# A change to a kernel

A Trainium2 kernel in Tile. Each change is traced through the code before it is run; then its result is given, and at the end why.

## The inputs

From the reference program:

~~~python
kernel_name = 'mk_gnn_ffn_d2_gnn_r16_4c6610'
~~~

The reference program's inputs, by name, type and shape:

~~~text
x: float32 [3125, 256]
src: int32 [103125]
dst: int32 [103125]
L0_gnn_W1: float32 [256, 256]
L0_gnn_al1: float32 [256]
L0_gnn_ar1: float32 [256]
L0_gnn_b1: float32 [256]
L0_gnn_W2: float32 [256, 256]
L0_gnn_al2: float32 [256]
L0_gnn_ar2: float32 [256]
L0_gnn_b2: float32 [256]
L0_gnn_W3: float32 [256, 256]
L0_gnn_al3: float32 [256]
L0_gnn_ar3: float32 [256]
L0_gnn_b3: float32 [256]
L0_ffn_gate_w: float32 [256, 16]
L0_ffn_gate_b: float32 [16]
L0_ffn_w1: float32 [16, 256, 512]
L0_ffn_w2: float32 [16, 256, 512]
L0_ffn_w3: float32 [16, 512, 256]
L1_gnn_W: float32 [256, 256]
L1_gnn_M: float32 [256, 256]
L1_ffn_W1: float32 [256, 1024]
L1_ffn_b1: float32 [1024]
L1_ffn_Wg: float32 [1024, 8]
L1_ffn_bg: float32 [8]
L1_ffn_Wd: float32 [8, 1024, 256]
L1_ffn_bd: float32 [8, 256]
~~~

## The kernel

This version passes the check below. Parts that the changes do not touch are left out, as marked.

~~~python
from contextlib import ExitStack
import math
import concourse.bass as bass
import concourse.tile as tile
from concourse import mybir
from concourse.bass import ds
from concourse.masks import make_identity
from concourse._compat import with_exitstack
F32 = mybir.dt.float32
F16 = mybir.dt.float16
BF16 = mybir.dt.bfloat16
I32 = mybir.dt.int32
# ... lines 13 to 15 left out
OP = mybir.AluOpType
# ... lines 17 to 19 left out
P = 128
N = 3125
NT = 25
LAST = N - (NT - 1) * P
NP = NT * P
D = 256
KD = D // P
# ... lines 27 to 34 left out
NX0, HID0 = 16, 512
NX1, HID1 = 8, 1024
EPS = 1e-5
CHUNK = 512
# ... lines 39 to 41 left out
    return bass.AP(tensor=ap.tensor, offset=ap.offset, ap=[[0, P], [1, n]])
def build_adjacency(tc, src, dst, ident, ct, neg):
    nc = tc.nc
    with tc.tile_pool(name="edges", bufs=1) as ep, \
# ... lines 46 to 52 left out
        nc.gpsimd.iota(iota_s, pattern=[[1, P]], base=0, channel_multiplier=0,
                       allow_small_or_imprecise_dtypes=True)
        iota_k = ep.tile([P, NT * W], F16, name="iota_k")
        nc.gpsimd.iota(iota_k, pattern=[[1, NT * W]], base=1, channel_multiplier=0,
                       allow_small_or_imprecise_dtypes=True)
# ... lines 58 to 60 left out
        with tc.tile_pool(name="eps", bufs=2, space=PSUM) as pp:
# ... lines 62 to 119 left out
             tc.tile_pool(name="acc", bufs=1, space=PSUM) as ap_, \
# ... lines 121 to 129 left out
                    acc = ap_.tile([P, 4, 512], F32, name="acc")
# ... lines 131 to 178 left out
        mv = one.tile([P, NT, 2], F32, name="mv")
        for t in range(NT):
            st = wp.tile([P, 6], F32, name="st")
            nc.vector.bn_stats(st, x[:, t])
            nc.vector.bn_aggr(mv[:, t], st)
        rstd = one.tile([P, NT], F32, name="rstd")
# ... lines 185 to 194 left out
    ps = pp.tile([P, D], F32, name="ps_m")
# ... lines 196 to 199 left out
    for j, to in enumerate((el, er)):
# ... lines 201 to 206 left out
    at = wp.tile([P, n, e], F32, name="fm_at")
    nc.vector.tensor_tensor(at, p, m[:, :, None].to_broadcast([P, n, e]), op=OP.is_equal)
    places = iota[:, None, :].to_broadcast([P, n, e])
    nc.vector.tensor_tensor(at, at, places, op=OP.mult)
# ... lines 211 to 280 left out
                    acc = op_.tile([P, D + 1], F32, name="acc")
# ... lines 282 to 304 left out
                    yT = wp.tile([P, KD, P], F32, name="yT")
# ... lines 306 to 342 left out
                a = ep.tile([P, KD, HID0], F32, name="w1")
                nc.sync.dma_start(a, w1[e].rearrange("(k p) h -> p k h", p=P))
                b = ep.tile([P, KD, HID0], F32, name="w2")
                nc.scalar.dma_start(b, w2[e].rearrange("(k p) h -> p k h", p=P))
                o = ep.tile([P, nh, D], F32, name="w3")
                nc.sync.dma_start(o, w3[e].rearrange("(k p) f -> p k f", p=P))
                for c, n in CHUNKS:
                    hid = hp.tile([P, nh, CHUNK], F32, name="hid")
# ... lines 351 to 390 left out
    nh = HID1 // P
# ... lines 392 to 404 left out
    row = cp.tile([nh, P], F32, name="t_b1r")
# ... lines 406 to 408 left out
        ps = pp.tile([P, nh], F32, name="ps_b1")
# ... lines 410 to 414 left out
    a, b1, g, gb, d, db, ones = weights
    nh = HID1 // P
# ... lines 417 to 430 left out
            pz = pg.tile([P, CHUNK // P, NX1], F32, name="ps_z")
# ... lines 432 to 452 left out
CAP0 = 512
EACH = 3
# ... lines 455 to 460 left out
ROW0 = D + 2
# ... lines 462 to 466 left out
    before = cp.tile([P, P], BF16, name="before")
    nc.gpsimd.memset(before, 1.0)
    nc.gpsimd.affine_select(before, before, pattern=[[1, P]], compare_op=OP.is_gt, fill=0.0, base=0,
                            channel_multiplier=-1)
    every = cp.tile([P, P], BF16, name="every")
    nc.gpsimd.memset(every, 1.0)
    return before, every
def table(nc, pool, behind, func):
    one = pool.tile([P, 1], F32, name="table")
    nc.scalar.activation(one, behind[:, 0:1], func, scale=0.0, bias=1.0)
def keep_warm(nc, ps, held, rows, times):
    for _ in range(times):
        nc.tensor.matmul(ps, held, rows, start=True, stop=True)
def independent(tc, group, made):
    tc.declare_no_dep(made.ins, group=group, reason="rows of different tokens")
    tc.add_to_no_dep_group(group, made.ins)
class Router:
    def __init__(self, tc, cp, ident, eps, iota, count, rows, sums, gate_w, gate_b, table):
        nc = self.nc = tc.nc
        self.table = table
        self.tc, self.ident, self.eps, self.iota, self.rows, self.sums = tc, ident, eps, iota, rows, sums
        self.before, self.every = count
# ... lines 489 to 501 left out
        nc.vector.tensor_scalar(self.off, self.real, -float(NX0 * NP), float(NX0 * NP), op0=OP.mult, op1=OP.add)
        self.pre = cp.tile([P, NT + 1, NX0], BF16, name="pre0")
        nc.gpsimd.memset(self.pre[:, 0], 0.0)
# ... lines 505 to 514 stand in the diff
        rstd = wp.tile([P, 2, n], F32, name="g_rstd")
        own = []
# ... lines 517 to 534 stand in the diff
                for k in range(KD):
                    nc.tensor.transpose(ps[:, k], row[:, k * P:(k + 1) * P], self.ident)
                xT = wp.tile([P, KD, P], F32, name="g_xT")
                nc.scalar.copy(xT, ps)
# ... lines 539 to 552 stand in the diff
            nc.vector.tensor_tensor(wt[:, 1], m2, wt[:, 0], op=OP.mult)
            sel = wp.tile([P, n, NX0], BF16, name="g_sel")
# ... lines 555 to 565 stand in the diff
            for j, hot in enumerate((hot1, hot2)):
                nc.vector.tensor_tensor(hot, hot, place, op=OP.mult)
# ... lines 568 to 570 left out
            for i, t in enumerate(tiles):
                other = rp.tile([P, ROW0], F32, name="row2")
                nc.scalar.copy(other[:, :D], own[i][:, :D])
                for j, row in enumerate((own[i], other)):
                    nc.gpsimd.tensor_copy(row[:, D:D + 1], self.node[:, t:t + 1])
                    nc.gpsimd.tensor_copy(row[:, D + 1:], wt[:, j, i:i + 1])
# ... lines 577 to 589 stand in the diff
        own = cp.tile([1, NX0], F32, name="more_own")
        nc.vector.tensor_scalar(own, total, float(EACH * P + SHARE), None, op0=OP.is_gt)
        nc.vector.scalar_tensor_tensor(end[:, 0, NX0:], total, float(EACH * P), own, op0=OP.is_gt, op1=OP.add)
# ... lines 593 to 595 left out
        table = self.table
        nc.vector.tensor_scalar(table[:, 2, 0:1], end[:, 4, 2 * NX0 - 1:], float(2 * BETWEEN), None, op0=OP.is_gt)
        slot = cp.tile([1, SUBS], F32, name="more_slot")
        nc.gpsimd.iota(slot, pattern=[[1, SUBS]], base=0, channel_multiplier=0, allow_small_or_imprecise_dtypes=True)
        last = cp.tile([1, SUBS], F32, name="more_last")
        nc.gpsimd.iota(last, pattern=[[0, SUBS // 2], [SHARE, 2]], base=NX0 * NP, channel_multiplier=0,
                       allow_small_or_imprecise_dtypes=True)
# ... lines 603 to 605 left out
        expert = cp.tile([1, SUBS], F32, name="more_expert")
# ... lines 607 to 610 left out
        nc.vector.tensor_reduce(skip, done, AX.X, OP.add)
        nc.vector.tensor_tensor(slot, slot, skip, op=OP.subtract)
# ... lines 613 to 618 stand in the diff
    nq = EACH
    with tc.tile_pool(name="rw", bufs=3) as ep, tc.tile_pool(name="rx", bufs=2) as xp, \
         tc.tile_pool(name="rs", bufs=2) as sp, tc.tile_pool(name="ry", bufs=3) as yp, \
         tc.tile_pool(name="rm", bufs=1) as mp, tc.tile_pool(name="rw3", bufs=2) as op_, \
         tc.tile_pool(name="rpt", bufs=2, space=PSUM) as tp, \
         tc.tile_pool(name="rp1", bufs=2, space=PSUM) as pp, \
# ... lines 625 to 631 stand in the diff
            for k in range(KD):
                ps = tp.tile([P, EACH * P], F32, name="ps_x")
                for q in range(nq):
                    nc.tensor.transpose(ps[:, q * P:(q + 1) * P], xs[:, q, k * P:(k + 1) * P], ident)
                nc.scalar.copy(xsT[:, k], ps)
            return xs, xsT
        def fetch(e, behind):
# ... lines 639 to 648 stand in the diff
            return a, b, o
        def first(xsT, a, b):
            hid = xp.tile([P, nh, EACH * P], F32, name="hid")
            for j in range(nh):
                p1 = pp.tile([P, EACH * P], F32, name="ps_h1")
                p2 = pp.tile([P, EACH * P], F32, name="ps_h2")
                for ps, w in ((p1, a), (p2, b)):
                    for k in range(KD):
                        nc.tensor.matmul(ps, w[:, k, j * P:(j + 1) * P], xsT[:, k], start=(k == 0),
                                         stop=(k == KD - 1))
                s = sp.tile([P, EACH * P], F32, name="silu")
                nc.scalar.activation(s, p1, AF.Silu)
                nc.vector.tensor_tensor(hid[:, j], s, p2, op=OP.mult)
            return hid, s
        def second(e, xs, hid, o, between=None):
            who = xp.tile([P, nq], I32, name="who")
            nc.gpsimd.tensor_copy(who, xs[:, :, D])
            for q in range(nq):
                if q == nq - 1 and between:
                    between()
                ps = po.tile([P, D], F32, name="ps_o")
                for j in range(nh):
                    nc.tensor.matmul(ps, hid[:, j, q * P:(q + 1) * P], o[:, j], start=(j == 0),
                                     stop=(j == nh - 1))
                y = yp.tile([P, D], F32, name="y")
                nc.vector.tensor_scalar(y, ps, xs[:, q, D + 1:D + 2], None, op0=OP.mult)
                independent(tc, f"sums{e}", nc.gpsimd.indirect_dma_start(
                    out=sums[:, :], out_offset=bass.IndirectOffsetOnAxis(ap=who[:, q:q + 1], axis=0),
                    in_=y, in_offset=None, bounds_check=NP + CAP0 - 1, oob_is_err=True, compute_op=OP.add))
# ... lines 678 to 697 left out
            ps = tp.tile([P, KD, P], F32, name="ps_x")
# ... lines 699 to 712 left out
            ps = tp.tile([P, nh, P], F32, name="ps_x")
# ... lines 714 to 718 left out
        def second_more(slot, xs, hid, own):
# ... lines 720 to 723 left out
            for half, *_ in own:
                y = yp.tile([P, D], F32, name="y")
                nc.vector.tensor_scalar(y[:SHARE], ps[half], xs[half, D + 1:D + 2], None, op0=OP.mult)
                who = yp.tile([P, 1], I32, name="who1")
                nc.gpsimd.tensor_copy(who[:SHARE], xs[half, D:D + 1])
# ... lines 729 to 739 stand in the diff
            more = [first_more((e - 3) // 2)] if e % 2 and 0 <= e - 3 < 2 * BETWEEN else []
            if e + 1 < NX0:
                turned = turn(e + 1)
# ... lines 743 to 745 left out
        keep_warm(nc, po.tile([P, D], F32, name="ps_o"), ident, hid[:, nh - 1, :D], 16)
# ... lines 747 to 757 left out
def routed_top1(tc, x, xnT, ident, iota, count, weights, rows, out, over):
    nc = tc.nc
    before, every = count
    (a, b1, (g, fold), gb), (d, bd) = weights
    nh = HID1 // P
    with tc.tile_pool(name="u1", bufs=1) as cp:
        first = cp.tile([P, NX1], F32, name="first")
        nc.gpsimd.iota(first, pattern=[[NP, NX1]], base=0, channel_multiplier=0,
                       allow_small_or_imprecise_dtypes=True)
        node = cp.tile([P, NT], F32, name="node")
        nc.gpsimd.iota(node, pattern=[[P, NT]], base=0, channel_multiplier=1,
                       allow_small_or_imprecise_dtypes=True)
# ... lines 770 to 775 left out
        pre = cp.tile([P, NT + 1, NX1], BF16, name="pre")
        nc.vector.memset(pre[:, 0], 0.0)
        table = cp.tile([1, 2, SLOTS], I32, name="table")
        warm = cp.tile([P, P], F32, name="warm")
        nc.gpsimd.memset(warm, 0.0)
        rest = cp.tile([1, 1], I32, name="rest")
# ... lines 782 to 806 left out
                ps = pg.tile([P, CHUNK // P, NX1], F32, name="ps_z")
# ... lines 808 to 813 left out
                sel = wp.tile([P, nt, NX1], BF16, name="sel")
# ... lines 815 to 825 left out
                to = wp.tile([P, nt], I32, name="to")
# ... lines 827 to 833 left out
                    row = rp.tile([P, ROW1], F32, name="row")
# ... lines 835 to 886 left out
                who = sp.tile([P, 1], I32, name="who")
# ... lines 888 to 912 left out
        def pools(stack, bufs):
            return [stack.enter_context(tc.tile_pool(name=name, bufs=b, **kw)) for name, b, kw in (
# ... lines 915 to 918 left out
        more = nc.values_load(rest[0:1, 0:1], min_val=0, max_val=1, skip_runtime_bounds_check_because="0 or 1")
        with tc.If(more > 0), ExitStack() as stack:
            slots(range(USUAL, SLOTS), pools(stack, 2))
PAIR = 2 * P
GROUPS = [(c, min(PAIR, N - c)) for c in range(0, N, PAIR)]
LIMIT = 60.0
# ... lines 925 to 930 stand in the diff
SOME = 6
ROW = D + 2
APART = 2
FEW = 2 * APART
# ... lines 935 to 937 left out
BATCH_OF = 4
BATCHES_OF = [(t, k, min(BATCH_OF, n - k)) for t, n in SLOTS_OF for k in range(0, n, BATCH_OF)]
RING = 5
# ... lines 941 to 947 left out
def attention_weights(tc, cp, one, layers, i, behind=None):
    nc = tc.nc
    w, al, ar, b = layers[i]
    we = cp.tile([P, KD, D + 2], F32, name="we")
    at = cp.tile([P, 2, D], F32, name="wa")
    bt = cp.tile([P, D], F32, name="wb")
    if behind is not None:
        for to in (we[:, 0], at[:, 0], at[:, 1], bt):
# ... lines 956 to 959 left out
    def products(behind=None):
# ... lines 961 to 972 left out
def block(big, d=D):
    return big.tile([P, NT * ROW], F32, name="big")[:, :NT * d].rearrange("p (t d) -> p t d", d=d)
class Sources:
    def __init__(self, tc, big, small):
        self.nc = tc.nc
        self.h = block(big, ROW)
        self.rho = self.h[:, :, D + 1]
        self.lr = small.tile([P, 2, NT], F32, name="lr")
        for to in (self.h[:, NT - 1], self.lr[:, :, NT - 1]):
            self.nc.gpsimd.memset(to, 0.0)
    def put(self, pp, t, r, xTs, w, at=()):
        self.keep(t, r, self.multiply(pp, r, xTs, w, at))
    def multiply(self, pp, r, xTs, w, at=()):
        nc, pss = self.nc, []
        for i, xT in enumerate(xTs):
            ps = at[i] if i < len(at) else pp.tile([P, D + 2], F32, name="ps_m")
# ... lines 989 to 992 left out
    def keep(self, t, r, pss):
        nc, n = self.nc, len(pss)
        for i, ps in enumerate(pss):
            nc.vector.tensor_scalar(self.lr[:r, :, t + i], ps[:r, D:], -HELD, HELD, op0=OP.max, op1=OP.min)
        nc.scalar.activation(self.h[:r, t:t + n, D], self.lr[:r, 0, t:t + n], AF.Exp, scale=0.2)
# ... lines 998 to 1004 stand in the diff
        top = cp.tile([P, 4], F32, name="top")
        x = block(big)
        with tc.tile_pool(name="dp", bufs=6) as pmp, tc.tile_pool(name="ds", bufs=2) as sp, \
             tc.tile_pool(name="dpa", bufs=2, space=PSUM) as ap_, \
             tc.tile_pool(name="dpm", bufs=2, space=PSUM) as pp:
            first = ExitStack()
# ... lines 1011 to 1013 left out
            we, bt, products = attention_weights(tc, wl, cp, layers, 0)
# ... lines 1015 to 1025 left out
            mv = small.tile([P, NT, 2], F32, name="mv")
            rstd = small.tile([P, 2, NT], F32, name="rstd")
            def statistics(t0, n):
                for t in range(t0, t0 + n):
                    st = sp.tile([P, 6], F32, name="st")
# ... lines 1031 to 1038 left out
            turned = ap_.tile([P, 2, CHUNK], F32, name="acc")
            made = ap_.tile([P, 2, CHUNK], F32, name="acc")
# ... lines 1041 to 1043 left out
            def turn(a):
                c, n = GROUPS[a]
                xTs = []
                for j, q in enumerate(range(0, n, P)):
                    t, r = (c + q) // P, min(P, n - q)
                    xn = sp.tile([P, D], F32, name=f"y{j}")
                    (nc.gpsimd if j else nc.vector).tensor_scalar(xn, x[:, t], mv[:, t, 0:1], rstd[:, 0, t:t + 1],
                                                                  op0=OP.subtract, op1=OP.mult)
                    to = turned[:, a % 2, j * D:(j + 1) * D]
                    for k in range(KD):
                        nc.tensor.transpose(to[:, k * P:(k + 1) * P], xn[:, k * P:(k + 1) * P], ident)
                    xT = sp.tile([P, KD, P], F32, name=f"yT{j}")
                    nc.scalar.copy(xT, to.rearrange("p (k r) -> p k r", k=KD))
                    xTs.append(xT[:, :, :r])
                return xTs
# ... lines 1059 to 1064 left out
            for a, (c, n) in enumerate(GROUPS):
# ... lines 1066 to 1070 left out
                if 2 * a == EARLY - 2:
                    spreads(EARLY, NT - EARLY)
                    locator.finish(0, pp, mv[:, NT - 1, 0:1])
                later = turn(a + 1) if a + 1 < len(GROUPS) else None
                now.put(pp, c // P, min(P, n), xTs, we, [made[:, a % 2, :D + 2]])
# ... lines 1076 to 1083 stand in the diff
                                        ident)
                tau = sp.tile([P, PAIR], F32, name="tau")
                nc.scalar.activation(tau[:, :n], ps[:, :n], AF.Exp, scale=-0.8)
                return tau
            def onward_steps(at, y, t, r, name, nxt, w, save):
                held = {}
                def turn():
                    ps = pp.tile([P, KD, P], F32, name="ps_m")
                    for k in range(KD):
                        nc.tensor.transpose(ps[:, k, :r], y()[:r, k * P:(k + 1) * P], ident[:r, :r])
                    yT = held["yT"] = sp.tile([P, KD, P], F32, name=name)
                    nc.scalar.activation(yT[:, :, :r], ps[:, :, :r], AF.Relu)
# ... lines 1096 to 1106 left out
            later = []
            tau_next = None
# ... lines 1109 to 1111 left out
            for i in range(3):
                last = i == 2
                bt_i = bt
                if last:
                    wp = third.enter_context(tc.tile_pool(name="ro", bufs=2))
# ... lines 1117 to 1124 stand in the diff
                    we_n, bt, products = attention_weights(tc, wl, cp, layers, i + 1, now.rho[:, NT - 1:])
                    products()
                apart_now, now_apart = i == 1, []
                if apart_now:
                    hold = ExitStack()
                    hp = hold.enter_context(tc.tile_pool(name="hp", bufs=1))
                    raws[0] = hp
                    hq = hold.enter_context(tc.tile_pool(name="hq", bufs=1, space=PSUM))
                    def finished(t, acc, b=bt_i, nxt=nxt, w=we_n):
# ... lines 1134 to 1137 left out
                        soon.extend(onward_steps(now_step[0] + 1, lambda: acc, t, P, "yT1", nxt, w, None))
                    now_apart += apart.events(finished)
# ... lines 1140 to 1153 stand in the diff
                        for q, t, r in tiles:
                            xi = sp.tile([P, D], F32, name=f"y{q // P}")
                            nc.sync.dma_start(xi[:r], x_in[t * P:t * P + r])
                            nc.gpsimd.tensor_tensor(xi[:r], xi[:r], bt_i[:r], op=OP.add)
                            rest.append(xi)
# ... lines 1159 to 1168 stand in the diff
                            locator.find(FIND.index((a, s)) + 1, kp, tau[:, 0:1])
                        later.sort(key=lambda e: e[0])
                        while later and later[0][0] <= s:
# ... lines 1172 to 1182 left out
                        else:
                            of = (s + FEW) % NT if last and a == 0 else s
                            pm = pmp.tile([P, PAIR], F32, name="pm")
                            nc.vector.scalar_tensor_tensor(pm[:, :n], tau[:, :n], now.rho[:, of:of + 1],
                                                           edges[:, of, :n], op0=OP.max, op1=OP.mult)
# ... lines 1188 to 1193 stand in the diff
                            prepare[a, s]()
                        if apart_now and (a, s) == (APART, BEGIN):
                            apart.begin(hp, hq, pp, now.lr)
# ... lines 1197 to 1203 left out
                        if s == 2 and fills:
                            for e in empties:
                                nc.gpsimd.tensor_scalar(e, tau[:, 0:1], 0.0, None, op0=OP.mult)
                        if s % 8 == 2 and fills:
                            fills.pop(0)()
# ... lines 1209 to 1215 stand in the diff
                        if r0 <= P // 2:
                            both = sp.tile([P, D], F32, name="y1")
                            nc.scalar.copy(both[:r0], acc[P // 2:P // 2 + r0, 0, :D])
                            nc.scalar.copy(col[:r0, 1:], acc[P // 2:P // 2 + r0, 0, D:D + 1])
                            nc.vector.tensor_tensor(both[:r0], acc[:r0, 0, :D], both[:r0], op=OP.add)
                            nc.vector.tensor_tensor(col[:r0, 1:], weight, col[:r0, 1:], op=OP.add)
                            weight, acc = col[:r0, 1:], both[:, None]
                        nc.vector.tensor_scalar(col[:r0, :nt], weight, 1e-30, None, op0=OP.max)
# ... lines 1224 to 1230 stand in the diff
                                to, add = y[:r], b[:r]
# ... lines 1232 to 1242 stand in the diff
                            for k in range(KD):
                                nc.tensor.transpose(ps[:, k, :r], rest[j][:r, k * P:(k + 1) * P], ident[:r, :r])
                            yT = sp.tile([P, KD, P], F32, name=f"yT{j}")
# ... lines 1246 to 1263 left out
                if apart_now:
                    hold.close()
                nc.vector.tensor_reduce(top[:, i:i + 1], now.lr, AX.XY, OP.max, apply_absolute_value=True)
# ... lines 1267 to 1272 stand in the diff
            most = cp.tile([4, 1], F32, name="most")
            nc.vector.tensor_reduce(most, ps, AX.X, OP.max)
            ps = pp.tile([1, 4], F32, name="ps_m")
# ... lines 1276 to 1282 stand in the diff
        st = wp.tile([P, 6], F32, name="n_st")
        nc.vector.bn_stats(st, x[:, t0 + i])
        nc.vector.bn_aggr(mv[:, i], st)
    rstd = wp.tile([P, n], F32, name="n_rstd")
# ... lines 1287 to 1291 left out
        ps = pp.tile([P, KD, P], F32, name="ps_n")
# ... lines 1293 to 1295 left out
def dense_sum(tc, x, xnT, counts, ws, wm, ident, eps, total):
    nc = tc.nc
    with tc.tile_pool(name="s1", bufs=1) as cp, tc.tile_pool(name="sb", bufs=4) as bp, \
         tc.tile_pool(name="sy", bufs=2) as yp, \
         tc.tile_pool(name="spm", bufs=2, space=PSUM) as mp, tc.tile_pool(name="spo", bufs=2, space=PSUM) as po, \
         tc.tile_pool(name="spt", bufs=2, space=PSUM) as tp:
        seen = cp.tile([P, NT * len(GROUPS)], F32, name="seen")
        msg = cp.tile([P, NT, 2, D], F32R, name="msg")
        for t0, n in PIECES:
            normalised(nc, yp, tp, x, t0, n, xnT, ident, eps)
            for t in range(t0, t0 + n):
                ps = mp.tile([P, D], F32, name="ps_m")
# ... lines 1308 to 1311 left out
        later = []
# ... lines 1313 to 1316 left out
            acc = po.tile([P, 2, 2, D], F32, name="acc")
# ... lines 1318 to 1338 left out
        row = cp.tile([P, 1], F32, name="seen_row")
# ... lines 1340 to 1342 left out
        ps = mp.tile([1, 1], F32, name="ps_m")
        nc.tensor.matmul(ps, row, ones, start=True, stop=True)
# ... lines 1345 to 1348 left out
def hidden_weights(nc, cp, w1, b1, wg, bg, behind):
    nh = HID1 // P
    a = cp.tile([P, KD, HID1], F32, name="t_w1")
    nc.gpsimd.tensor_copy(a[:, 0, 0:1], behind)
    nc.sync.dma_start(a, w1.rearrange("(k p) f -> p k f", p=P))
    g = cp.tile([P, nh, QUAD], F32, name="t_wg")
    nc.gpsimd.memset(g, 0.0)
    nc.gpsimd.tensor_copy(g[:, 0, 0:1], behind)
    nc.sync.dma_start(g[:, :, :NX1], wg.rearrange("(k p) e -> p k e", p=P))
    gb = cp.tile([P, NX1], F32, name="t_bg")
    nc.gpsimd.tensor_copy(gb[:, 0:1], behind)
    nc.sync.dma_start(gb, spread(bg, NX1))
    fold = cp.tile([P, NX1], F32, name="t_fold")
    nc.gpsimd.memset(fold, 0.0)
    for q in range(0, P, QUAD):
        nc.gpsimd.affine_select(fold, fold, pattern=[[-1, NX1]], compare_op=OP.not_equal, fill=1.0, base=-q,
                                channel_multiplier=1)
    col = cp.tile([P, nh], F32, name="t_b1")
    nc.gpsimd.tensor_copy(col[:, 0:1], behind)
    nc.sync.dma_start(col, b1.rearrange("(k p) -> p k", p=P))
    return a, col, (g, fold), gb
# ... lines 1370 to 1393 left out
        self.ident = ident
# ... lines 1395 to 1488 left out
    def __init__(self, tc, cp, op, at, counts):
        nc = self.nc = tc.nc
        self.low, self.low32, self.key, self.op, self.counts = at.low, at.low32, at.key, op, counts
        self.iota_s = cp.tile([P, P], F16, name="iota_s")
        nc.gpsimd.iota(self.iota_s, pattern=[[1, P]], base=0, channel_multiplier=0,
                       allow_small_or_imprecise_dtypes=True)
        self.iota_k = cp.tile([P, KP], F16, name="iota_k")
        nc.gpsimd.iota(self.iota_k, pattern=[[1, KP]], base=1, channel_multiplier=0,
                       allow_small_or_imprecise_dtypes=True)
        self.made = {}
        end = GROUPS[-1][1]
        nc.gpsimd.memset(counts_of(counts, len(GROUPS) - 1)[:, :, end:end + end % 2], 0.0)
# ... lines 1501 to 1553 left out
    def __init__(self, tc, cp, dram, locator, before, every, ident, top):
        nc = self.nc = tc.nc
        self.cp, self.dram, self.locator, self.ident, self.top = cp, dram, locator, ident, top
        self.before, self.every = before, every
        self.ends = cp.tile([P, FEW + 1, 2], F32, name="ends")
        self.key = cp.tile([P, FEW], F32, name="heavy_key")
        self.width = sum(n for _, n in SLOTS_OF)
        self.who = cp.tile([P, self.width], I32, name="apart_who")
        self.table = dram.tile([N, ROW], F32, name="apart_rows")
# ... lines 1563 to 1657 left out
    def fetch(self, b):
        nc = self.nc
        row = self.hp.tile([P, BATCH_OF, ROW], F32, name="apart_row", bufs=RING)
        q = sum(m for _, _, m in BATCHES_OF[:b])
        for j in range(BATCHES_OF[b][2]):
            nc.gpsimd.indirect_dma_start(
                out=row[:, j], out_offset=None, in_=self.table[:, :],
                in_offset=bass.IndirectOffsetOnAxis(ap=self.who[:, q + j:q + j + 1], axis=0))
        self.ring[b] = row
# ... lines 1667 to 1727 left out
def routed(ctx: ExitStack, tc: tile.TileContext, i: dict, out: bass.AP, over):
    nc = tc.nc
    const = ctx.enter_context(tc.tile_pool(name="const", bufs=1))
    dram = ctx.enter_context(tc.tile_pool(name="dram", bufs=1, space=DRAM))
    ident, eps, iota = constants(tc, const)
    count = counters(tc, const)
    rows0 = dram.tile([NX0 * NP + P, ROW0], F32, name="rows0")
    rows = dram.tile([NX1 * NP + P, ROW1], F32, name="rows1")
    sums = dram.tile([NP + CAP0, D], F32, name="sums0")
    layers = [[i[f"L0_gnn_{n}{j}"] for n in ("W", "al", "ar", "b")] for j in (1, 2, 3)]
    big = ctx.enter_context(tc.tile_pool(name="big", bufs=2))
    early = ctx.enter_context(tc.tile_pool(name="early", bufs=1))
# ... lines 1740 to 1754 stand in the diff
    weights = hidden, output_weights(nc, late, *(i["L1_ffn_" + n] for n in ("Wd", "bd")))
    routed_top1(tc, x, xnT, ident, iota[:, NX0 - NX1:], count, weights, rows, out, over[:, 1:2])
def load_nodes(nc, x, x_in, first=0, end=NT):
# ... lines 1758 to 1776 left out
def general(ctx: ExitStack, tc: tile.TileContext, i: dict, out: bass.AP):
    nc = tc.nc
    const = ctx.enter_context(tc.tile_pool(name="gen", bufs=1))
# ... lines 1780 to 1828 left out
~~~

## The check

Each version is built for the chip and then run in the instruction-level simulator with its race detector on. The run must end, and the outputs must be finite and agree with the reference within bounds. A version can fail by a data race, a semaphore race, a deadlock, NaN or inf, wrong values, a read of memory that it has not written, or a refusal by the build. The simulator fills memory that was never written with NaN and refuses most reads of bytes that still belong to an earlier tile. Tile gives a tile its slot at its first write; tiles of one tag take their slots in the order in which the code first writes them, while other ready work may be reordered; a deadlock over slots is found when the kernel is built.

## Change 1, to the kernel above

~~~diff
--- before.py
+++ after.py
@@ -505,10 +505,19 @@
         self.first = cp.tile([P, NX0], F32, name="first0")
         nc.gpsimd.iota(self.first, pattern=[[NP, NX0]], base=0, channel_multiplier=0,
                        allow_small_or_imprecise_dtypes=True)
+        self.sent = 0
+        self.bump = cp.tile([P, 1], F32, name="bump")
         self.node = cp.tile([P, NT], F32, name="node0")
         nc.gpsimd.iota(self.node, pattern=[[P, NT]], base=0, channel_multiplier=1,
                        allow_small_or_imprecise_dtypes=True)
-    def group(self, wp, rp, pp, x, t0, n):
+    def reserve(self, pp):
+        nc = self.nc
+        ps = pp.tile([P, 1], F32, name="ps_z")
+        nc.tensor.matmul(ps, self.every, self.pre[:, self.sent, 0:1], start=True, stop=True)
+        nc.vector.tensor_scalar(self.bump, ps, -1.0, float(EACH * P), op0=OP.mult, op1=OP.add)
+        nc.vector.tensor_scalar(self.bump, self.bump, 0.0, None, op0=OP.max)
+        nc.vector.tensor_tensor(self.first[:, 0:1], self.first[:, 0:1], self.bump, op=OP.add)
+    def group(self, wp, rp, pp, x, t0, n, apart=False, before_last=False):
         tc, nc = self.tc, self.nc
         tiles = range(t0, t0 + n)
         mv = wp.tile([P, n, 2], F32, name="g_mv")
@@ -517,18 +526,19 @@
         def norm():
             for i, t in enumerate(tiles):
                 st = wp.tile([P, 6], F32, name="g_st")
-                nc.vector.bn_stats(st, x[:, t])
+                nc.vector.bn_stats(st, x[:, i])
                 nc.vector.bn_aggr(mv[:, i], st)
             nc.scalar.activation(rstd[:, 1], mv[:, :, 1], AF.Sqrt, bias=self.eps)
-            table(nc, wp, rstd[:, 1], AF.Exp)
+            if not apart:
+                table(nc, wp, rstd[:, 1], AF.Exp)
             nc.vector.reciprocal(rstd[:, 0], rstd[:, 1])
-            nc.sync.dma_start(self.sums[t0 * P:(t0 + n) * P].rearrange("(t p) f -> p t f", p=P), x[:, t0:t0 + n])
+            nc.sync.dma_start(self.sums[t0 * P:(t0 + n) * P].rearrange("(t p) f -> p t f", p=P), x[:, :n])
         z = wp.tile([P, n, NX0], F32, name="g_z")
         def gate():
             pz = pp.tile([P, n, NX0], F32, name="ps_z")
             for i, t in enumerate(tiles):
                 row = rp.tile([P, ROW0], F32, name="row")
-                nc.vector.tensor_scalar(row[:, :D], x[:, t], mv[:, i, 0:1], rstd[:, 0, i:i + 1], op0=OP.subtract,
+                nc.vector.tensor_scalar(row[:, :D], x[:, i], mv[:, i, 0:1], rstd[:, 0, i:i + 1], op0=OP.subtract,
                                         op1=OP.mult)
                 own.append(row)
                 ps = pp.tile([P, KD, P], F32, name="ps_x")
@@ -539,14 +549,15 @@
                 for k in range(KD):
                     nc.tensor.matmul(pz[:, i], xT[:, k], self.gw[:, k], start=(k == 0), stop=(k == KD - 1))
             nc.vector.tensor_tensor(z, pz, self.gb[:, None, :].to_broadcast([P, n, NX0]), op=OP.add)
-        def send():
+        chosen = []
+        def choose():
             m1, hot1 = first_max(nc, wp, z, n, NX0, self.iota)
             nc.vector.scalar_tensor_tensor(z, hot1, -BIG, z, op0=OP.mult, op1=OP.add)
             m2, hot2 = first_max(nc, wp, z, n, NX0, self.iota)
             wt = wp.tile([P, 2, n], F32, name="g_wt")
             nc.vector.tensor_tensor(m2, m2, m1, op=OP.subtract)
             nc.scalar.activation(m2, m2, AF.Exp)
-            if t0 + n == NT - 1:
+            if before_last:
                 table(nc, wp, m2, AF.Sqrt)
             nc.vector.tensor_scalar(wt[:, 0], m2, 1.0, None, op0=OP.add)
             nc.vector.reciprocal(wt[:, 0], wt[:, 0])
@@ -555,11 +566,16 @@
             both = wp.tile([P, n, NX0], F32, name="g_both")
             nc.vector.tensor_tensor(both, hot1, hot2, op=OP.add)
             nc.vector.tensor_tensor(sel, both, self.real[:, t0:t0 + n, None].to_broadcast([P, n, NX0]), op=OP.mult)
-            for i, t in enumerate(tiles):
-                nc.vector.tensor_tensor(self.pre[:, t + 1], self.pre[:, t], sel[:, i], op=OP.add)
+            k = self.sent
+            self.sent += n
+            for i in range(n):
+                nc.vector.tensor_tensor(self.pre[:, k + i + 1], self.pre[:, k + i], sel[:, i], op=OP.add)
+            chosen.extend((hot1, hot2, wt, sel, k))
+        def send():
+            hot1, hot2, wt, sel, k = chosen
             rank = pp.tile([P, n, NX0], F32, name="ps_z")
             nc.tensor.matmul(rank, self.before, sel, start=True, stop=False)
-            nc.tensor.matmul(rank, self.every, self.pre[:, t0:t0 + n], start=False, stop=True)
+            nc.tensor.matmul(rank, self.every, self.pre[:, k:k + n], start=False, stop=True)
             place = wp.tile([P, n, NX0], F32, name="g_place")
             nc.vector.tensor_tensor(place, rank, self.first[:, None, :].to_broadcast([P, n, NX0]), op=OP.add)
             to = wp.tile([P, 2, n], I32, name="g_to")
@@ -577,13 +593,15 @@
                     independent(tc, "rows0", nc.gpsimd.indirect_dma_start(
                         out=self.rows[:, :], out_offset=bass.IndirectOffsetOnAxis(ap=to[:, j, i:i + 1], axis=0),
                         in_=row, in_offset=None, bounds_check=NX0 * NP - 1, oob_is_err=False))
-        return norm, gate, send
+        return norm, gate, choose, send
     def finish(self, cp, pp, over):
         nc = self.nc
         total = pp.tile([1, NX0], F32, name="ps_z")
         nc.tensor.matmul(total, self.every[:, 0:1], self.pre[:, NT], start=True, stop=True)
-        nc.scalar.copy(self.pre[0:1, 0], total)
-        keep_warm(nc, pp.tile([P, (NT + 1) * NX0], F32, name="ps_x"), self.every, self.pre.rearrange("p t e -> p (t e)"), 32)
+        places = cp.tile([1, NX0], F32, name="more_total")
+        nc.vector.tensor_copy(places, total)
+        nc.vector.tensor_tensor(places[:, 0:1], places[:, 0:1], self.bump[0:1], op=OP.add)
+        total = places
         nc.vector.tensor_reduce(over, total, AX.X, OP.max)
         end = cp.tile([1, 5, 2 * NX0], F32, name="more_end")
         nc.vector.memset(end, 0.0)
@@ -613,6 +631,52 @@
         nc.vector.tensor_scalar(slot, slot, float(SHARE), float(EACH * P), op0=OP.mult, op1=OP.add)
         nc.vector.scalar_tensor_tensor(slot, expert, float(NP), slot, op0=OP.mult, op1=OP.add)
         nc.vector.tensor_tensor(table[:, 1], slot, last, op=OP.min)
+class FirstExpert:
+    def __init__(self, tc, room, wp, ident, rows, sums, w1, w2, w3):
+        nc = self.nc = tc.nc
+        self.tc, self.wp, self.ident, self.rows, self.sums = tc, wp, ident, rows, sums
+        nh = HID0 // P
+        parts = [KD * HID0, KD * HID0, nh * D, EACH * ROW0, KD * EACH * P, nh * EACH * P, EACH]
+        at = [sum(parts[:k]) for k in range(len(parts) + 1)]
+        a, b, o, xs, xsT, hid, who = (room[:, at[k]:at[k + 1]] for k in range(len(parts)))
+        self.a, self.b = (to.rearrange("p (k h) -> p k h", k=KD) for to in (a, b))
+        self.o = o.rearrange("p (k f) -> p k f", k=nh)
+        self.xs = xs.rearrange("p (q f) -> p q f", q=EACH)
+        self.xsT = xsT.rearrange("p (k r) -> p k r", k=KD)
+        self.hid = hid.rearrange("p (j r) -> p j r", j=nh)
+        self.who = who.bitcast(I32)
+        for to, w in ((self.a, w1), (self.b, w2), (self.o, w3)):
+            nc.sync.dma_start(to, w[0].rearrange("(k p) h -> p k h", p=P))
+    def load(self):
+        self.nc.sync.dma_start(self.xs, self.rows[:EACH * P].rearrange("(q p) f -> p q f", p=P))
+    def turn(self, pp):
+        nc = self.nc
+        for q in range(EACH):
+            ps = pp.tile([P, KD, P], F32, name="ps_m")
+            for k in range(KD):
+                nc.tensor.transpose(ps[:, k], self.xs[:, q, k * P:(k + 1) * P], self.ident)
+            nc.scalar.copy(self.xsT[:, :, q * P:(q + 1) * P], ps)
+        nc.gpsimd.tensor_copy(self.who, self.xs[:, :, D])
+    def first(self, ap_, j, u):
+        nc = self.nc
+        if u == 0:
+            self.ps = ap_.tile([P, 2, CHUNK], F32, name="acc")
+        for k in range(KD):
+            nc.tensor.matmul(self.ps[:, u, :EACH * P], (self.a, self.b)[u][:, k, j * P:(j + 1) * P], self.xsT[:, k],
+                             start=(k == 0), stop=(k == KD - 1))
+        if u:
+            nc.scalar.activation(self.hid[:, j], self.ps[:, 0, :EACH * P], AF.Silu)
+            nc.vector.tensor_tensor(self.hid[:, j], self.hid[:, j], self.ps[:, 1, :EACH * P], op=OP.mult)
+    def second(self, pp, q):
+        nc, nh = self.nc, HID0 // P
+        ps = pp.tile([P, D], F32, name="ps_m")
+        for j in range(nh):
+            nc.tensor.matmul(ps, self.hid[:, j, q * P:(q + 1) * P], self.o[:, j], start=(j == 0), stop=(j == nh - 1))
+        y = self.wp.tile([P, D], F32, name=f"yT{q % 2}")
+        nc.vector.tensor_scalar(y, ps, self.xs[:, q, D + 1:D + 2], None, op0=OP.mult)
+        independent(self.tc, "sums0", nc.gpsimd.indirect_dma_start(
+            out=self.sums[:, :], out_offset=bass.IndirectOffsetOnAxis(ap=self.who[:, q:q + 1], axis=0),
+            in_=y, in_offset=None, bounds_check=NP + CAP0 - 1, oob_is_err=True, compute_op=OP.add))
 def routed_experts(tc, x, room, ident, rows, sums, places, w1, w2, w3, load):
     nc = tc.nc
     nh = HID0 // P
@@ -625,7 +689,7 @@
          tc.tile_pool(name="rp2", bufs=2, space=PSUM) as po:
         def turn(e):
             xs = xp.tile([P, nq, ROW0], F32, name="xs")
-            for q, n in ((0, nq),) if e else ((0, 1), (1, 1), (2, nq - 2)):
+            for q, n in ((0, nq),) if e > 1 else ((0, 1), (1, 1), (2, nq - 2)):
                 at = e * NP + q * P
                 nc.sync.dma_start(xs[:, q:q + n], rows[at:at + n * P].rearrange("(q p) f -> p q f", p=P))
             xsT = xp.tile([P, KD, EACH * P], F32, name="xsT")
@@ -639,10 +703,10 @@
             a = ep.tile([P, KD, HID0], F32, name="w1")
             b = ep.tile([P, KD, HID0], F32, name="w2")
             o = op_.tile([P, nh, D], F32, name="w3")
-            if 0 < e < 3:
+            if 1 < e < 4:
                 for to in (a, b, o):
                     nc.gpsimd.tensor_copy(to[:, 0, 0:1], behind)
-            dma = (nc.sync if 0 < e < 3 else nc.scalar).dma_start
+            dma = (nc.sync if e < 4 else nc.scalar).dma_start
             dma(a, w1[e].rearrange("(k p) h -> p k h", p=P))
             dma(b, w2[e].rearrange("(k p) h -> p k h", p=P))
             dma(o, w3[e].rearrange("(k p) f -> p k f", p=P))
@@ -729,11 +793,12 @@
                 nc.gpsimd.indirect_dma_start(
                     out=sums[:, :], out_offset=bass.IndirectOffsetOnAxis(ap=who[:SHARE], axis=0), in_=y[:SHARE],
                     in_offset=None, bounds_check=NP + CAP0 - 1, oob_is_err=True, compute_op=OP.add)
-        turned = turn(0)
+        weights = fetch(1, None)
+        turned = turn(1)
         behind = turned[1][:, 0, 0:1]
-        for e in range(NX0):
-            a, b, o = fetch(e, behind)
-            if e == 2:
+        for e in range(1, NX0):
+            a, b, o = weights if e == 1 else fetch(e, behind)
+            if e == 3:
                 load(behind)
             xs, xsT = turned
             hid, s = first(xsT, a, b)
@@ -925,6 +990,9 @@
 WARM = 24
 FIND = [(0, 2), (1, 12), (3, 4), (4, 16)]
 FINISH = [(0, 20), (2, 16), (4, 4), (5, 16)]
+PARTS_OF = [(a, c, n) for a, (c, n) in enumerate(GROUPS)]
+LATE = 2
+LAST_PARTS = PARTS_OF[:10] + PARTS_OF[12:] + PARTS_OF[10:11] + [(11, 11 * PAIR + q, P) for q in (0, P)]
 TERMS = 18
 EARLIER = 16
 EARLY = 8
@@ -998,7 +1066,8 @@
         nc.scalar.activation(self.rho[:r, t:t + n], self.lr[:r, 0, t:t + n], AF.Exp, scale=0.8)
         for i, ps in enumerate(pss):
             nc.scalar.activation(self.h[:r, t + i, :D], ps[:r, :D], AF.Copy, scale=self.h[:r, t + i, D:D + 1])
-def dense_attention(tc, dram, counts, x_in, big, ident, eps, layers, src, dst, rows, high, make_router, over, count):
+def dense_attention(tc, dram, counts, x_in, big, ident, eps, layers, src, dst, rows, high, make_router, over, count,
+                    make_first, during):
     nc = tc.nc
     with tc.tile_pool(name="dw", bufs=1) as cp, tc.tile_pool(name="dwl", bufs=2) as wl, \
          tc.tile_pool(name="dsm", bufs=2) as small:
@@ -1076,8 +1145,8 @@
                 xTs = later
                 for pair in pairs_now:
                     counter.add(kp, pair)
-            def terms(now, a):
-                c, n = GROUPS[a]
+            def terms(now, part):
+                c, n = part[1:3]
                 ps = pp.tile([P, PAIR], F32, name="ps_m")
                 for q in range(0, n, P):
                     nc.tensor.transpose(ps[:, q:q + P], now.lr[:, 1, (c + q) // P:(c + q) // P + 1].to_broadcast([P, P]),
@@ -1117,8 +1186,7 @@
                     rp = third.enter_context(tc.tile_pool(name="ror", bufs=4))
                     zp = third.enter_context(tc.tile_pool(name="rop", bufs=1, space=PSUM))
                     router = make_router(third.enter_context(tc.tile_pool(name="roc", bufs=1)))
-                    y_out = block(big)
-                    nc.gpsimd.memset(y_out[:, NT - 1], 0.0)
+                    expert = make_first(block(big, ROW).rearrange("p t d -> p (t d)"), sp)
                     nxt, we_n = None, None
                 else:
                     nxt = Sources(tc, big, small)
@@ -1140,14 +1208,17 @@
                 order = ExitStack()
                 if apart_now:
                     order.enter_context(tc.manual_schedule())
-                for a, (c, n) in enumerate(GROUPS):
-                    if apart_now and a < APART:
-                        continue
+                parts = LAST_PARTS if last else PARTS_OF[APART:] if apart_now else PARTS_OF
+                for at, (a, c, n) in enumerate(parts):
                     tiles = [(q, (c + q) // P, min(P, n - q)) for q in range(0, n, P)]
+                    following = parts[at + 1:at + 2]
+                    short = bool(following) and following[0][2] <= P // 2
                     edges = counts_of(counts, a)
+                    if c > GROUPS[a][0]:
+                        edges = edges[:, :, c - GROUPS[a][0]:]
                     ahead = list(pairs[a + 1]) if i == 0 and a + 1 < len(GROUPS) else []
                     ready = []
-                    tau = tau_next or terms(now, a)
+                    tau = tau_next or terms(now, parts[at])
                     acc = ap_.tile([P, 2, CHUNK], F32, name="acc")
                     rest = []
                     if last:
@@ -1159,10 +1230,10 @@
                     for s in range(NT):
                         now_step[0] = (a - APART) * NT + s
                         if s == (EARLIER if apart_now else TERMS):
-                            if a + 1 < len(GROUPS):
-                                tau_next = terms(now, a + 1)
+                            if following:
+                                tau_next = terms(now, following[0])
                             else:
-                                tau_next = None if last else terms(nxt, 0 if apart_now else APART)
+                                tau_next = None if last else terms(nxt, PARTS_OF[0 if apart_now else APART])
                         if i == 0 and (a, s) in FINISH:
                             locator.finish(FINISH.index((a, s)) + 1, pp)
                         if i == 0 and (a, s) in FIND:
@@ -1188,6 +1259,8 @@
                             for j, (q, t, r) in enumerate(tiles):
                                 nc.tensor.matmul(acc[:r, j, :D + 1], pm[:, q:q + r], now.h[:, of, :D + 1], start=(s == 0),
                                                  stop=(s == NT - 1))
+                        if last and (a, s) == (2, 0):
+                            during(expert.a[:, 0, 0:1])
                         while ready and ready[0][0] <= s:
                             counter.add(kp, ready.pop(0)[1])
                         if i == 0 and (a, s) in prepare:
@@ -1209,7 +1282,11 @@
                         if ahead and s % 3 == 0:
                             counter.make(ahead[0], ACT_OH, tau[:, 0:1] if a == 0 and s < 6 else None)
                             ready.append((s + 2, ahead.pop(0)))
-                    def divide(tiles=tiles, acc=acc, rest=rest, b=bt_i, last=last):
+                    if last:
+                        y_out = wl.tile([P, KD, D + 2], F32, name="we")[:, :, :D]
+                        if n <= P // 2:
+                            nc.gpsimd.memset(y_out[:, 0], 0.0)
+                    def divide(tiles=tiles, acc=acc, rest=rest, b=bt_i, last=last, y_out=y_out if last else None):
                         col = sp.tile([P, 2], F32, name="col")
                         nt, r0 = len(tiles), tiles[0][2]
                         weight = acc[:r0, :nt, D]
@@ -1224,7 +1301,7 @@
                         nc.vector.reciprocal(col[:r0, :nt], col[:r0, :nt])
                         for j, (q, t, r) in enumerate(tiles):
                             if last:
-                                to, add = y_out[:r, t], rest[j][:r]
+                                to, add = y_out[:r, j], rest[j][:r]
                             else:
                                 y = sp.tile([P, D], F32, name=f"y{j}")
                                 rest.append(y)
@@ -1232,11 +1309,21 @@
                             nc.vector.scalar_tensor_tensor(to, acc[:r, j, :D], col[:r, j:j + 1], add, op0=OP.mult,
                                                            op1=OP.add)
                     later = [(at - NT, what) for at, what in later]
-                    sooner = 2 if a == len(GROUPS) - 2 else 5 if i == 0 and a == len(GROUPS) - 1 else 0
-                    later.append((8 - sooner, divide))
-                    if last:
-                        norm, gate, send = router.group(wp, rp, zp, y_out, tiles[0][1], len(tiles))
-                        later += [(9 - sooner, norm), (11 - sooner, gate), (14 - sooner, send)]
+                    sooner = 2 if short else 5 if i == 0 and a == len(GROUPS) - 1 else 0
+                    if last and following:
+                        norm, gate, choose, send = router.group(wp, rp, zp, y_out, tiles[0][1], len(tiles),
+                                                                before_last=len(parts) - at == 2)
+                        more = NT if short else 0
+                        if len(parts) - at == 2:
+                            more = -3
+                        later += [(8 - sooner, divide), (9 - sooner + more, norm), (11 - sooner + more, gate),
+                                  (14 - sooner + more, choose), (14 - sooner + more, send)]
+                        if len(parts) - at == LATE + 1:
+                            later += [(14, lambda: router.reserve(zp)), (14, expert.load)]
+                    elif last:
+                        norm, gate, choose, send = router.group(wp, rp, zp, y_out, tiles[0][1], len(tiles), apart=True)
+                    else:
+                        later.append((8 - sooner, divide))
                     for j, (q, t, r) in enumerate(tiles if not last else []):
                         def onward(j=j, t=t, r=r, rest=rest, nxt=nxt, w=we_n, save=(i == 0)):
                             ps = pp.tile([P, KD, P], F32, name="ps_m")
@@ -1267,6 +1354,23 @@
                 now = nxt
             for _, what in later:
                 what()
+            with tc.manual_schedule():
+                expert.turn(pp)
+                divide()
+                expert.first(ap_, 0, 0)
+                norm()
+                expert.first(ap_, 0, 1)
+                expert.first(ap_, 1, 0)
+                gate()
+                expert.first(ap_, 1, 1)
+                expert.first(ap_, 2, 0)
+                choose()
+                expert.first(ap_, 2, 1)
+                expert.first(ap_, 3, 0)
+                send()
+                expert.first(ap_, 3, 1)
+                for q in range(EACH):
+                    expert.second(pp, q)
             router.finish(wp, zp, over)
             ps = pp.tile([4, P], F32, name="ps_m")
             nc.tensor.transpose(ps, top, ident)
@@ -1276,7 +1380,6 @@
             nc.tensor.transpose(ps, most, ident[:4, :4])
             nc.vector.tensor_reduce(high, ps, AX.X, OP.max)
             third.close()
-    return y_out
 def normalised(nc, wp, pp, x, t0, n, xnT, ident, eps):
     mv = wp.tile([P, n, 2], F32, name="n_mv")
     for i in range(n):
@@ -1740,15 +1843,20 @@
     more = early.tile([1, 3, SUBS], I32, name="more")
     with tc.tile_pool(name="counts", bufs=1) as kp:
         counts = kp.tile([P, NT * ((len(GROUPS) - 1) * PAIR + 64)], U8, name="counts")
-        x = dense_attention(tc, dram, counts, i["x"], big, ident, eps, layers, i["src"], i["dst"], (rows0, rows),
-                            over[:, 3:4], lambda cp: Router(tc, cp, ident, eps, iota, count, rows0, sums,
-                                                            i["L0_ffn_gate_w"], i["L0_ffn_gate_b"], more), over[:, 0:1], count)
+        experts = tuple(i["L0_ffn_" + n] for n in ("w1", "w2", "w3"))
+        hidden = []
+        def during(behind):
+            hidden.extend(hidden_weights(nc, early, *(i["L1_ffn_" + n] for n in ("W1", "b1", "Wg", "bg")), behind))
+        dense_attention(tc, dram, counts, i["x"], big, ident, eps, layers, i["src"], i["dst"], (rows0, rows),
+                        over[:, 3:4], lambda cp: Router(tc, cp, ident, eps, iota, count, rows0, sums,
+                                                        i["L0_ffn_gate_w"], i["L0_ffn_gate_b"], more), over[:, 0:1], count,
+                        lambda room, wp: FirstExpert(tc, room, wp, ident, rows0, sums, *experts), during)
         with tc.tile_pool(name="s0", bufs=1) as sp:
             ws, wm = (sp.tile([P, KD, D], F32, name="s_" + n) for n in "WM")
-            hidden = hidden_weights(nc, early, *(i["L1_ffn_" + n] for n in ("W1", "b1", "Wg", "bg")), x[:, 0, 0:1])
             room = block(big).rearrange("p t d -> p (t d)")
             xnT = room.rearrange("p (k n) -> p k n", k=KD)
-            routed_experts(tc, x, room, ident, rows0, sums, more, *(i["L0_ffn_" + n] for n in ("w1", "w2", "w3")),
+            x = block(big)
+            routed_experts(tc, x, room, ident, rows0, sums, more, *experts,
                            lambda behind: [two_halves(nc, to, i["L1_gnn_" + n], behind) for to, n in ((ws, "W"), (wm, "M"))])
             dense_sum(tc, x, xnT, counts, ws, wm, ident, eps, over[:, 2:3])
     late = ctx.enter_context(tc.tile_pool(name="late", bufs=1))
~~~

### Trace

1. Hunks in order.
- `Router.__init__`: `sent = 0` and a [P,1] tile `bump`. New `reserve`, with a PSUM tile of tag `ps_z`. `group` gains `apart` and `before_last`.
- `norm` and `gate` index `x[:, i]` instead of `x[:, t]`, and the DMA into `sums` takes `x[:, :n]`.
- `send` splits into `choose` and `send`. `pre` is indexed by send count.
- `finish`: `total` is copied to SBUF as `places`, plus `bump`. `keep_warm` goes.
- `FirstExpert` is new, carved out of one `big` tile.
- `routed_experts` starts at expert 1, with `weights` fetched early.
- `PARTS_OF`, `LATE` and `LAST_PARTS` set a new order of parts for the last layer.
- `dense_attention`: `terms` takes a part. `y_out` becomes a per-part tile of tag `we` in pool `wl` (2 slots). The schedule of `later` changes, and the tail is a manual schedule.
- `routed`: `during`, `make_first`, and `x = block(big)`.

2. Room for `FirstExpert`. The parts are 1024, 1024, 4*256 = 1024, 3*258 = 774, 2*384 = 768, 4*384 = 1536 and 3, which sum to 6153 floats. The view is NT*ROW = 25*258 = 6450. Every slice lies inside it, and `who` is a 4-byte bitcast. Does the slot come free? `big` has 2 slots; layer 2's sources hold one, and the other held layer 1's, whose matmuls were traced earlier. That holds.

3. Part list. GROUPS has 13 entries, the last with c = 3072 and n = 53. `LAST_PARTS` is groups 0..9 (at 0..9), group 12 (at 10), group 10 (at 11), and group 11 in two halves of 128 (at 12 and 13): 14 parts. Tiles sent: 20 + 1 + 2 + 1 + 1 = 25 = NT, so `self.pre[:, NT]` in `finish` is the last count written.

4. Edge slice for the halves: `edges[:, :, c - GROUPS[a][0]:]` begins at 128 for at 13, and is cut with `:n` = 128. That is in range. The at 12 half uses columns 0..127.

5. `reserve`: does it see the right count? It is queued when `len(parts) - at == LATE + 1`, so at = 11, at time 14 after `choose` and `send` of the same part, also at 14. `later.sort(key=lambda e: e[0])` is a stable sort, so `self.sent` is 23 there. `bump` is max(0, 384 - count), read later by `finish`. Two later tiles then place expert 0's rows at 384 or above, and `places` carries the same shift. The numbers agree.

6. First trip, at = 0: `following` is group 1 with n = 256, so `short` is false, `sooner` = 0 and `more` = 0. `later += [(8 - sooner, divide), (9 - sooner + more, norm), ...` gives divide 8, norm 9, gate 11, choose 14, send 14. The entries are reduced by NT only when the next part ends, so during at 1 they fire at s = 8, 9, 11, 14. `divide` writes `y_out` before `norm` reads it. The two tiles that `tiles[0][1], len(tiles)` names lie in `y_out[:, 0]` and `y_out[:, 1]`, matching `x[:, i]`.

7. Middle trip, at = 9: `short` is true since 53 <= 64, so `sooner` = 2 and `more` = 25. Divide is at 6, norm 32, gate 34, choose and send 37. Divide fires in at 10; the rest fire in at 11 at s = 7, 9, 12. Meanwhile at 10 memsets its own `we` tile and divides at s = 8 of at 11. Can three `we` tiles be alive? At 8's tile is done by s = 11 of at 9, so only those of at 9 and at 10 are held: 2 of 2 slots. The pool `rp` holds 2 + 1 own rows out of 4. No cycle appears.

8. Trip at = 12: `following` is the second half, n = 128, and 128 <= 64 is false, so `short` is false and `sooner` = 0. `len(parts) - at` = 14 - 12 = 2, hence `more = -3`. Entries: divide at 8 - 0 = 8; norm at 9 - 0 - 3 = 6; gate at 11 - 3 = 8; choose and send at 11. Does anything run this `divide` earlier? It is appended only once, by that list, with no `more` in its time.

9. Following that into at = 13. The list is sorted, and `while later and later[0][0] <= s:` takes the head. The body of that loop is left out; its condition shows entries leaving in order of time. At s = 6 the head is `norm` of at 12, while `divide` stays until s = 8. `norm` issues `nc.vector.bn_stats(st, x[:, i])` with x the fresh `wl.tile([P, KD, D + 2], F32, name="we")[:, :, :D]` of at 12. Who has written it? The memset is guarded by `if n <= P // 2:`, and n is 128, so not that. The only other writer is `to, add = y_out[:r, j], rest[j][:r]` in `divide`, two steps later in program order.

10. Could reordering save it? Tile takes dependencies from the traced order: a read traced before a write becomes a write-after-read edge, so the late `divide` is held behind `norm`, not the reverse. The same `norm` also sends `x[:, :n]` by `nc.sync.dma_start` into `sums` for tile 22, ahead of its data. `gate` at 8 follows `divide` at 8 by the stable sort, so only `norm` is early. The read is thus of a tile with no write behind it, whose slot, if it has one, last held at 10's rows.

11. Remaining places. Last trip, at = 13: `following` is empty, so nothing is queued, and the manual tail calls `divide()`, `norm()`, `gate()`, `choose()`, `send()` in the right order, using the closures of that part. `expert.turn` follows `expert.load`, queued at 14 of at 11 and run in at 12. `hid` in `first` is written by the Silu before the product reads it. `x = block(big)` in `routed` must be written in left-out lines of `routed_experts` before `dense_sum` reads it; those lines are not shown.

12. Weighing. The schedule for at = 12 places `norm` before the `divide` that first writes its operand, on every schedule. Expected first failure: a read of a never-written tile, met either when the read finds no written tile or in the simulator at `bn_stats` or the DMA. NaN downstream, or a refusal by the builder for a tile without a slot, are the less likely names for the same fault. Space and PSUM sums cannot be formed from the printed lines.

Verdict before the run: it reads memory that it has not written, or goes out of bounds (chance of passing: 6 in 100).

### Result

The version read memory that it had not written, or went out of bounds.

~~~text
RuntimeError: Attempt to read data for sbuf tensor we_10223 (id: 1826) accessed memory that's uninitialized
~~~

## Trying a fix

Steps 8 and 9 found it: `we_10223` carries the tag of `y_out`, and at 12 `norm` comes due at 6, its writer `divide` at 8. `more = -3` is the fault; the repair must advance `divide` too, which `sooner = 3` does.

~~~diff
--- before.py
+++ after.py
@@ -1316,5 +1316,5 @@
                         more = NT if short else 0
                         if len(parts) - at == 2:
-                            more = -3
+                            sooner = 3
                         later += [(8 - sooner, divide), (9 - sooner + more, norm), (11 - sooner + more, gate),
                                   (14 - sooner + more, choose), (14 - sooner + more, send)]
~~~

For at 12 the times become divide 5, norm 6, gate 8, choose and send 11, so the write is traced before both reads of `y_out`, and the router steps keep their early times. At 12's accumulation ends before step 5 of at 13, and the slot left by at 10's `we` tile is free. No tile is added. The remaining risk is a fault hidden later, in the manual tail, the reserved places or the left-out lines that fill `x`. Chance of passing: 88 in 100.

The patched version passed the check.

The run confirms the repair in the simulator; the patched version was not run on a chip. It cures the fault: `divide` is traced before `norm`, and the early router times stay, so nothing of the change is given up. "the repair must advance `divide` too" is too strong: by the printed times, dropping `more = -3` would give 8 before 9, though that was not run.

## Why change 1 failed

The deciding rule is that Tile orders the accesses to a tile as the code traces them; a read traced before the tile's first write has no write to wait for. The passing run, in which only the time of `divide` for at 12 differs (5 in place of 8), bears it out.

Before the change one `sooner` moved `divide`, `norm`, `gate` and `send` alike, so their order held.

On the chip (not run) the results would also be wrong: tile 22 would get statistics from whatever bytes lay there, and those bytes would go into `sums`.

The trace in hindsight. The forecast was right, and steps 8 and 9 decided it. Step 9 rested on the left-out body of the loop over `later`, and took only its printed condition. Step 11 left open who writes `x = block(big)`; the patched version keeps that line and passes, so that doubt is settled for the check. Step 10's stale slot contents are not what the refused read found: the message says `uninitialized`.

To carry over. When a change moves queued steps by separate offsets, recompute every step's time for each special case and check that the step that writes a tile still comes before each step that reads it.
